# Phase-two scheduling of the Mamba-style mixer: PSUM pool used by the chunk-state update, and the point at which each y half-chunk is evacuated and gated

A Trainium2 kernel in raw Bass, reviewed for correctness before it was run.

## The reference

~~~python
import numpy as np
import jax
import jax.numpy as jnp
def _softmax(x, axis=-1):
    return jax.nn.softmax(x, axis=axis)
def _gelu(x):
    return jax.nn.gelu(x, approximate=True)
def _silu(x):
    return jax.nn.silu(x)
def _sigmoid(x):
    return jax.nn.sigmoid(x)
def _layernorm(x, axis=-1, eps=1e-05):
    m = jnp.mean(x, axis=axis, keepdims=True)
    v = jnp.var(x, axis=axis, keepdims=True)
    return (x - m) / jnp.sqrt(v + eps)
def _scatter_add(tgt, idx, src, axis=0):
    return tgt.at[idx].add(src)
def _segment_sum(src, seg, n):
    return jax.ops.segment_sum(src, seg, n)
kernel_name = 'mk_seq_postln_d1_jaxref_r4_0d8c9d'
def setup_inputs(seed: int=0):
    np.random.seed(seed)
    _w = jnp.asarray
    def _L0_attn_setup():
        import jax, jax.numpy as jnp
        import numpy as np
        D_MODEL = 512
        D_STATE = 128
        D_CONV = 4
        EXPAND = 2
        D_HEAD = 64
        D_INNER = EXPAND * D_MODEL
        N_HEADS = D_INNER // D_HEAD
        CONV_DIM = D_INNER + 2 * D_STATE
        D_IN_PROJ = 2 * D_INNER + 2 * D_STATE + N_HEADS
        CHUNK = 64
        EPS = 1e-05
        def _forward(u, W_in, conv_w, conv_b, dt_bias, A_log, Dp, norm_w, W_out):
            b, l, _ = u.shape
            zxbcdt = u @ W_in.T
            z = zxbcdt[..., :D_INNER]
            xBC = zxbcdt[..., D_INNER:D_INNER + CONV_DIM]
            dt = zxbcdt[..., D_INNER + CONV_DIM:]
            xpad = jnp.pad(xBC, ((0, 0), (D_CONV - 1, 0), (0, 0)))
            xBC = sum((xpad[:, w:w + l, :] * conv_w[:, w] for w in range(D_CONV))) + conv_b
            xBC = jax.nn.silu(xBC)
            x = xBC[..., :D_INNER]
            Bm = xBC[..., D_INNER:D_INNER + D_STATE]
            Cm = xBC[..., D_INNER + D_STATE:]
            dt = jax.nn.softplus(dt + dt_bias)
            A = -jnp.exp(A_log)
            c = l // CHUNK
            dtc = dt.reshape(b, c, CHUNK, (h_ := N_HEADS))
            dA_cs = jnp.cumsum(dtc * A, axis=2)
            xc = x.reshape(b, c, CHUNK, N_HEADS, D_HEAD)
            Bc = Bm.reshape(b, c, CHUNK, D_STATE)
            Cc = Cm.reshape(b, c, CHUNK, D_STATE)
            mask = jnp.tril(jnp.ones((CHUNK, CHUNK), bool))
            diff = dA_cs[:, :, :, None, :] - dA_cs[:, :, None, :, :]
            L = jnp.exp(jnp.where(mask[None, None, :, :, None], diff, -jnp.inf))
            CB = jnp.einsum('bcin,bcjn->bcij', Cc, Bc)
            M = CB[..., None] * L * dtc[:, :, None, :, :]
            y_diag = jnp.einsum('bcijh,bcjhp->bcihp', M, xc)
            decay_last = jnp.exp(dA_cs[:, :, -1:, :] - dA_cs)
            states = jnp.einsum('bcsh,bcsn,bcshp->bchpn', decay_last * dtc, Bc, xc)
            chunk_decay = jnp.exp(dA_cs[:, :, -1, :])
            def step(s, inp):
                st, dec = inp
                return (s * dec[:, :, None, None] + st, s)
            s0 = jnp.zeros((b, N_HEADS, D_HEAD, D_STATE), u.dtype)
            _, prev = jax.lax.scan(step, s0, (states.transpose(1, 0, 2, 3, 4), chunk_decay.transpose(1, 0, 2)))
            prev = prev.transpose(1, 0, 2, 3, 4)
            y_off = jnp.einsum('bcin,bchpn,bcih->bcihp', Cc, prev, jnp.exp(dA_cs))
            y = y_diag + y_off + Dp[None, None, None, :, None] * xc
            y = y.reshape(b, l, D_INNER)
            yg = y * jax.nn.silu(z)
            yg = yg * jax.lax.rsqrt(jnp.mean(yg * yg, axis=-1, keepdims=True) + EPS)
            y = yg * norm_w
            return y @ W_out.T
        key = jax.random.key(seed)
        ks = jax.random.split(key, 8)
        B, L = (2, 1024)
        u = jax.random.normal(ks[0], (B, L, D_MODEL), jnp.float32)
        W_in = 0.02 * jax.random.normal(ks[1], (D_IN_PROJ, D_MODEL), jnp.float32)
        conv_w = 0.1 * jax.random.normal(ks[2], (CONV_DIM, D_CONV), jnp.float32)
        conv_b = jnp.zeros((CONV_DIM,), jnp.float32)
        dt = jnp.exp(jax.random.uniform(ks[3], (N_HEADS,)) * (np.log(0.1) - np.log(0.001)) + np.log(0.001))
        dt = jnp.clip(dt, 0.0001, None)
        dt_bias = dt + jnp.log(-jnp.expm1(-dt))
        A_log = jnp.log(jax.random.uniform(ks[4], (N_HEADS,), minval=1.0, maxval=16.0))
        Dp = jnp.ones((N_HEADS,), jnp.float32)
        norm_w = jnp.ones((D_INNER,), jnp.float32)
        W_out = 0.02 * jax.random.normal(ks[5], (D_MODEL, D_INNER), jnp.float32)
        return {'u': u, 'W_in': W_in, 'conv_w': conv_w, 'conv_b': conv_b, 'dt_bias': dt_bias, 'A_log': A_log, 'Dp': Dp, 'norm_w': norm_w, 'W_out': W_out}
    _L0_attn_in = _L0_attn_setup()
    def _L0_ffn_setup():
        import jax, jax.numpy as jnp
        import numpy as np
        D_MODEL = 512
        D_EXPERT = 2048
        EPS = 1e-08
        def ternary_quant(w):
            scale = jnp.mean(jnp.abs(w)) + EPS
            q = jnp.clip(jnp.round(w / scale), -1.0, 1.0) * scale
            return w + jax.lax.stop_gradient(q - w)
        key = jax.random.key(seed)
        k_x, k_up, k_gate, k_down = jax.random.split(key, 4)
        std_in = 1.0 / np.sqrt(D_MODEL)
        std_exp = 1.0 / np.sqrt(D_EXPERT)
        return {'x': jax.random.normal(k_x, (4, 512, D_MODEL), dtype=jnp.float32), 'W_up': jax.random.normal(k_up, (D_EXPERT, D_MODEL), dtype=jnp.float32) * std_in, 'W_gate': jax.random.normal(k_gate, (D_EXPERT, D_MODEL), dtype=jnp.float32) * std_in, 'W_down': jax.random.normal(k_down, (D_MODEL, D_EXPERT), dtype=jnp.float32) * std_exp}
    _L0_ffn_in = _L0_ffn_setup()
    _d = {'L0_attn_u': _L0_attn_in['u'], 'L0_attn_W_in': _L0_attn_in['W_in'], 'L0_attn_conv_w': _L0_attn_in['conv_w'], 'L0_attn_conv_b': _L0_attn_in['conv_b'], 'L0_attn_dt_bias': _L0_attn_in['dt_bias'], 'L0_attn_A_log': _L0_attn_in['A_log'], 'L0_attn_Dp': _L0_attn_in['Dp'], 'L0_attn_norm_w': _L0_attn_in['norm_w'], 'L0_attn_W_out': _L0_attn_in['W_out'], 'L0_ffn_W_up': _L0_ffn_in['W_up'], 'L0_ffn_W_gate': _L0_ffn_in['W_gate'], 'L0_ffn_W_down': _L0_ffn_in['W_down']}
    _x0 = _d['L0_attn_u']
    _d['L0_attn_u'] = jax.random.normal(jax.random.fold_in(jax.random.key(seed), 1), (4, 1024, 512), dtype=_x0.dtype)
    del _x0
    return _d
def reference(L0_attn_u, L0_attn_W_in, L0_attn_conv_w, L0_attn_conv_b, L0_attn_dt_bias, L0_attn_A_log, L0_attn_Dp, L0_attn_norm_w, L0_attn_W_out, L0_ffn_W_up, L0_ffn_W_gate, L0_ffn_W_down):
    def _L0_attn_ref(u, W_in, conv_w, conv_b, dt_bias, A_log, Dp, norm_w, W_out):
        import jax, jax.numpy as jnp
        import numpy as np
        D_MODEL = 512
        D_STATE = 128
        D_CONV = 4
        EXPAND = 2
        D_HEAD = 64
        D_INNER = EXPAND * D_MODEL
        N_HEADS = D_INNER // D_HEAD
        CONV_DIM = D_INNER + 2 * D_STATE
        D_IN_PROJ = 2 * D_INNER + 2 * D_STATE + N_HEADS
        CHUNK = 64
        EPS = 1e-05
        def _forward(u, W_in, conv_w, conv_b, dt_bias, A_log, Dp, norm_w, W_out):
            b, l, _ = u.shape
            zxbcdt = u @ W_in.T
            z = zxbcdt[..., :D_INNER]
            xBC = zxbcdt[..., D_INNER:D_INNER + CONV_DIM]
            dt = zxbcdt[..., D_INNER + CONV_DIM:]
            xpad = jnp.pad(xBC, ((0, 0), (D_CONV - 1, 0), (0, 0)))
            xBC = sum((xpad[:, w:w + l, :] * conv_w[:, w] for w in range(D_CONV))) + conv_b
            xBC = jax.nn.silu(xBC)
            x = xBC[..., :D_INNER]
            Bm = xBC[..., D_INNER:D_INNER + D_STATE]
            Cm = xBC[..., D_INNER + D_STATE:]
            dt = jax.nn.softplus(dt + dt_bias)
            A = -jnp.exp(A_log)
            c = l // CHUNK
            dtc = dt.reshape(b, c, CHUNK, (h_ := N_HEADS))
            dA_cs = jnp.cumsum(dtc * A, axis=2)
            xc = x.reshape(b, c, CHUNK, N_HEADS, D_HEAD)
            Bc = Bm.reshape(b, c, CHUNK, D_STATE)
            Cc = Cm.reshape(b, c, CHUNK, D_STATE)
            mask = jnp.tril(jnp.ones((CHUNK, CHUNK), bool))
            diff = dA_cs[:, :, :, None, :] - dA_cs[:, :, None, :, :]
            L = jnp.exp(jnp.where(mask[None, None, :, :, None], diff, -jnp.inf))
            CB = jnp.einsum('bcin,bcjn->bcij', Cc, Bc)
            M = CB[..., None] * L * dtc[:, :, None, :, :]
            y_diag = jnp.einsum('bcijh,bcjhp->bcihp', M, xc)
            decay_last = jnp.exp(dA_cs[:, :, -1:, :] - dA_cs)
            states = jnp.einsum('bcsh,bcsn,bcshp->bchpn', decay_last * dtc, Bc, xc)
            chunk_decay = jnp.exp(dA_cs[:, :, -1, :])
            def step(s, inp):
                st, dec = inp
                return (s * dec[:, :, None, None] + st, s)
            s0 = jnp.zeros((b, N_HEADS, D_HEAD, D_STATE), u.dtype)
            _, prev = jax.lax.scan(step, s0, (states.transpose(1, 0, 2, 3, 4), chunk_decay.transpose(1, 0, 2)))
            prev = prev.transpose(1, 0, 2, 3, 4)
            y_off = jnp.einsum('bcin,bchpn,bcih->bcihp', Cc, prev, jnp.exp(dA_cs))
            y = y_diag + y_off + Dp[None, None, None, :, None] * xc
            y = y.reshape(b, l, D_INNER)
            yg = y * jax.nn.silu(z)
            yg = yg * jax.lax.rsqrt(jnp.mean(yg * yg, axis=-1, keepdims=True) + EPS)
            y = yg * norm_w
            return y @ W_out.T
        return _forward(u, W_in, conv_w, conv_b, dt_bias, A_log, Dp, norm_w, W_out)
    def _L0_ffn_ref(x, W_up, W_gate, W_down):
        import jax, jax.numpy as jnp
        import numpy as np
        D_MODEL = 512
        D_EXPERT = 2048
        EPS = 1e-08
        def ternary_quant(w):
            scale = jnp.mean(jnp.abs(w)) + EPS
            q = jnp.clip(jnp.round(w / scale), -1.0, 1.0) * scale
            return w + jax.lax.stop_gradient(q - w)
        wu = ternary_quant(W_up)
        wg = ternary_quant(W_gate)
        wd = ternary_quant(W_down)
        up = jnp.einsum('bsd,ed->bse', x, wu)
        gate = jnp.einsum('bsd,ed->bse', x, wg)
        hidden = jax.nn.silu(up) * gate
        return jnp.einsum('bse,de->bsd', hidden, wd)
    x = L0_attn_u
    x = _layernorm(x + _L0_attn_ref(x, L0_attn_W_in, L0_attn_conv_w, L0_attn_conv_b, L0_attn_dt_bias, L0_attn_A_log, L0_attn_Dp, L0_attn_norm_w, L0_attn_W_out), axis=-1)
    x = _layernorm(x + _L0_ffn_ref(x, L0_ffn_W_up, L0_ffn_W_gate, L0_ffn_W_down), axis=-1)
    return x
_drawn_inputs = setup_inputs
def setup_inputs(seed=0):
    import zlib
    import numpy as np
    out = dict(_drawn_inputs(seed))
    spreads = {'L0_attn_conv_b': (0.0, 0.1), 'L0_attn_Dp': (1.0, 0.2), 'L0_attn_norm_w': (1.0, 0.2)}
    factors = {}
    for name, (base, spread) in spreads.items():
        noise = np.random.default_rng([zlib.crc32(name.encode()), seed]).standard_normal(out[name].shape)
        drawn = base * np.exp(spread * noise) if base else spread * noise
        out[name] = jnp.asarray(drawn.astype(out[name].dtype))
    for name, factor in factors.items():
        out[name] = (out[name] * factor).astype(out[name].dtype)
    return out
~~~

## The kernel before

This version passed the check below.

Parts that the change does not touch are left out, as marked.

~~~python
from contextlib import ExitStack
from itertools import cycle
import concourse.bass as bass
from concourse import mybir
ALU = mybir.AluOpType
ACT = mybir.ActivationFunctionType
AX = mybir.AxisListType
F32 = mybir.dt.float32
F16 = mybir.dt.float16
F8 = mybir.dt.float8e4
RED = bass.bass_isa.ReduceOp
P = 128
U_TOP = 1024.0
W_TOP = 256.0
A_GAIN = 256.0
A_FLOOR = -60000.0
NORM_GAIN = 1024.0
HID_GAIN = 1.0 / 8.0
LN_EPS = 1e-5
RMS_EPS = 1e-5
QUANT_EPS = 1e-8
TINY = 1e-30
class Line:
    def __init__(self, clock, eng, sem, step=1):
        self.clock, self.eng, self.sem, self.step = clock, eng, sem, step
        self.count = 0
        self.seen = {}
        clock.lines.append(self)
    def did(self, ins):
        ins.then_inc(self.sem, self.step)
        self.count += self.step
        return (self.clock.epoch, self, self.count)
# ... lines 33 to 54 left out
def drain(*steps):
    total = max(n for _, n in steps)
    done = [0] * len(steps)
    for k in range(1, total + 1):
        for i, (gen, n) in enumerate(steps):
            while done[i] < (k * n + total - 1) // total:
                next(gen, None)
                done[i] += 1
def build(nc, u, uT, W_inT, conv_w, conv_b, dt_bias, A_log, Dp, norm_w, W_outT, W_upT, W_gateT, W_downT, out):
    B, L, D = u.shape
    DI = W_outT.shape[0]
    H = Dp.shape[0]
    CD = conv_w.shape[0]
    NS = (CD - DI) // 2
    HD = DI // H
    DE = W_upT.shape[1]
    DP = W_inT.shape[1]
    TAPS = conv_w.shape[1]
    HALO = TAPS - 1
    T = 512
    NT = B * L // T
    NC = T // P
    KD = D // P
    CT = CD // P
    XT = DI // P
    ET = DE // P
    EH = ET // 2
    ZW = DI // T
    HB = T // HD
    HQ = T // P
    assert L == 2 * T and NS == P and DI % T == 0 and D == T and HD * 2 == P
    clock = Clock()
    with ExitStack() as ctx:
        def sb(name, shape, dt=F32):
            return ctx.enter_context(nc.sbuf_tensor(name, shape, dt))
# ... lines 90 to 111 left out
        BT = sb("BT", [P, T])
        CTt = sb("CTt", [P, T])
        Btok = sb("Btok", [P, NC, P])
        xtok = sb("xtok", [P, NC, DI])
        S = sb("S", [P, DI])
# ... lines 117 to 125 left out
        WORK = 11272
# ... lines 127 to 149 left out
        am, at = cut(at, [4, DI], F16)
        xs, at = cut(at, [DI])
        yd, at = cut(at, [DI])
        at = max(at, mixer_end)
# ... lines 154 to 156 left out
        y, at = cut(at, [DI])
        zs2, at = cut(at, [2, DI])
        yT, at = cut(at, [2 * XT, P], F16)
        assert at <= WORK
        Wstage, _ = cut(0, [KD, DP])
        psM = [ctx.enter_context(nc.psum_tensor(f"psM{i}", [P, T], F32)) for i in range(4)]
        psF = [ctx.enter_context(nc.psum_tensor(f"psF{i}", [P, T], F32)) for i in range(4)]
        sems = []
        def line(eng, name, step=1):
            s = ctx.enter_context(nc.semaphore(name))
            sems.append(s)
            return Line(clock, eng, s, step)
        PE = line(nc.tensor, "pe_done")
        V = line(nc.vector, "dve_done")
        A = line(nc.scalar, "act_done")
        G = line(nc.gpsimd, "pool_done")
        LU = line(nc.sync, "uT_loaded", 16)
        LR = [line(nc.sync, f"u_loaded{c}", 16) for c in range(NC)]
        ST = [line(nc.sync, f"y_stored{c}", 16) for c in range(NC)]
        LS = line(nc.sync, "small_loaded", 16)
        LW = [line(nc.sync, f"w_loaded{i}", 16) for i in range(4)]
        SP = Line(clock, nc.sync, ctx.enter_context(nc.semaphore("sp_unused")))
        def barrier():
# ... lines 180 to 184 left out
            clock.turn()
        psM_turn, psF_turn = cycle(range(4)), cycle(range(4))
        am_turn = cycle(range(2))
        fth_turn, fp_turn, fh_turn, stage_turn = cycle(range(2)), cycle(range(2)), cycle(range(2)), cycle(range(2))
        psM_read, psF_read = [None] * 4, [None] * 4
        pre_read, acc_read, tnh_read, am_read = [None] * 2, [None] * 4, [None] * 2, [None] * 2
        fth_read, fp_read, fh_read, stage_read = [None] * 2, [None] * 2, [None] * 2, [None] * 2
        IN_INV, OUT_INV, UP_T, FS = (wsc[:, i:i + 1] for i in range(4))
# ... lines 193 to 205 left out
        def absmax_scale(src, top, out_inv, col):
            m = V.did(nc.vector.tensor_reduce(tmp[col], src, AX.X, ALU.max, apply_absolute_value=True))
            G.wait(m)
            m = G.did(nc.gpsimd.partition_all_reduce(tmp[col + 1], tmp[col], P, RED.max))
# ... lines 210 to 221 left out
        def setup():
# ... lines 223 to 251 left out
            for k in range(KD):
                V.wait(mk["W_inT", k])
                V.did(nc.vector.tensor_reduce(sums[:, k:k + 1], Wstage[:, k, :], AX.X, ALU.max,
                                              apply_absolute_value=True))
            V.wait(V.now())
            r = absmax_scale(sums[:, 0:KD], W_TOP, IN_INV, 0)
# ... lines 258 to 271 left out
        XH = XT // 2
        def out_weights():
            V.wait(mk["W_outT"])
            for x in range(XT):
                row = stageO[x // XH][:, x % XH, :]
                m = V.did(nc.vector.tensor_scalar(row, row, nw[:, x:x + 1], None, ALU.mult))
            yield
            V.wait(m)
            for i in range(2):
                m = V.did(nc.vector.tensor_reduce(tmp[4 + i], stageO[i], AX.XY, ALU.max, apply_absolute_value=True))
            V.wait(m)
            r = absmax_scale(wsc[:, 14:16], W_TOP * NORM_GAIN, OUT_INV, 2)
            V.wait(r)
            r = V.did(nc.vector.tensor_scalar(tmp[2], tmp[2], 1.0 / NORM_GAIN, None, ALU.mult))
            yield
            for a in range(0, XT, 2):
                src = stageO[a // XH][:, a % XH:a % XH + 2, :].rearrange("p x d -> p (x d)")
                hi, lo = (Wout[:, i, a:a + 2, :].rearrange("p x d -> p (x d)") for i in range(2))
                m = split(hi, lo, src, tmp[2], r)
                yield
            mk["Wout"] = list(m)
        def ffn_weights():
# ... lines 294 to 308 left out
            for n, (mat, piece) in enumerate(every):
                s, m = load(mat, piece)
                A.wait(m)
                stage_read[s] = A.did(nc.scalar.activation(stage[:, s, :], stage[:, s, :], ACT.Abs,
                                                           accum_out=sums[:, n:n + 1]))
                yield
            V.wait(A.now())
            m = V.did(nc.vector.tensor_reduce(sum3, sums.rearrange("p (m n) -> p m n", m=3), AX.X, ALU.add))
            G.wait(m)
            m = G.did(nc.gpsimd.partition_all_reduce(tot3, sum3, P, RED.add))
            yield
            V.wait(m)
            m = V.did(nc.vector.tensor_scalar(tot3, tot3, 1.0 / (DE * D), QUANT_EPS, ALU.mult, ALU.add))
            V.wait(m)
            V.did(nc.vector.tensor_scalar(wsc[:, 4:7], tot3, 0.5, None, ALU.mult))
# ... lines 324 to 330 left out
            for n, (mat, piece) in enumerate(every):
# ... lines 332 to 337 left out
                before = (dst, stage[:, s, :], s, thr[mat], m)
                yield
            finish_sign(*before)
            mk["ffnW"] = V.now()
# ... lines 342 to 345 left out
        def other_weights():
            out = out_weights()
            for _ in ffn_weights():
                next(out, None)
                yield
        def tile_scalars(par):
            q = sc[:, par, :]
            return [q[:, i:i + 1] for i in range(5)] + [q[:, 5:5 + CT]]
        def scale_u(par):
            umax, uall, su, comb, half, w_last = tile_scalars(par)
            V.wait(mk["uT"])
            m = V.did(nc.vector.tensor_reduce(umax, uTf[:, :, :], AX.XY, ALU.max, apply_absolute_value=True))
            G.wait(m)
            m = G.did(nc.gpsimd.partition_all_reduce(uall, umax, P, RED.max))
            yield
            V.wait(m)
            m = V.did(nc.vector.tensor_scalar(uall, uall, TINY, None, ALU.max))
# ... lines 363 to 366 left out
            mk["su"] = V.did(nc.vector.tensor_scalar(su, su, U_TOP, None, ALU.mult))
            V.did(nc.vector.tensor_scalar(half, comb, 0.5, None, ALU.mult))
            mk["comb", par] = V.did(nc.vector.tensor_scalar(w_last, cw[:, :, HALO], comb, None, ALU.mult))
            yield
        def split_u(par):
            su = tile_scalars(par)[2]
# ... lines 373 to 377 left out
            mk["uTs"] = parts
        def project(bank, cols, tok, n, width, channels_out):
            for k in range(KD):
                for wi, ui in ((0, 0), (0, 1), (1, 0)):
                    w = Win[:, wi, k, cols:cols + width]
                    x = uTs[:, ui, k, tok:tok + n]
                    slip()
                    i = nc.tensor.matmul(bank, w if channels_out else x, x if channels_out else w,
                                         start=(k == 0 and wi == ui), stop=(k == KD - 1 and wi == 1))
            return PE.did(i)
        def mixer_in(par, fresh):
            pre_turn, acc_turn, tnh_turn = cycle(range(2)), cycle(range(4)), cycle(range(2))
            umax, uall, su, comb, half, w_last = tile_scalars(par)
            if fresh:
                G.wait(mk.get("S_read"), mk.get("S_done"), *(mk.get(("halo", ct)) for ct in range(CT)))
                m = mk["halo_clear"] = G.did(nc.gpsimd.memset(halo[:, :, :], 0.0))
                mk["S_done"] = G.did(nc.gpsimd.memset(S[:, :], 0.0))
                G.wait(m, mk["S_done"])
            def project_dt():
                PE.wait(mk["uTs"])
                b = next(psM_turn)
                bank = psM[b]
                PE.wait(psM_read[b])
                for c in range(NC):
                    p = project(bank[:, c * H:(c + 1) * H], DI + CD, c * P, P, H, False)
# ... lines 403 to 407 left out
                raw, low, e, s2, q2, pl, dt, a, dldt, s_ = d
                def step(ins):
                    V.wait(V.did(ins))
                v = nc.vector
                V.wait(p, mk["negA"], mk.get("dt_read"), mk["comb", par])
                step(v.scalar_tensor_tensor(by_chunk(raw), by_chunk(bank[:, 0:NC * H]), comb, bc(dtb[:, :]),
                                            ALU.mult, ALU.add))
                psM_read[b] = [V.now()]
                step(v.tensor_scalar(low, raw, -1.0, None, ALU.mult))
                step(v.tensor_tensor(low, low, raw, ALU.min))
                A.wait(V.now())
                V.wait(A.did(nc.scalar.activation(e, low, ACT.Exp)))
                step(v.tensor_scalar(s_, e, 2.0, None, ALU.add))
                step(v.reciprocal(s_, s_))
                step(v.tensor_tensor(s_, s_, e, ALU.mult))
                step(v.tensor_tensor(q2, s_, s_, ALU.mult))
                yield
                step(v.tensor_scalar(pl, q2, 1.0 / 15, None, ALU.mult))
                for odd in (13, 11, 9, 7, 5, 3):
                    step(v.scalar_tensor_tensor(pl, pl, 1.0 / odd, q2, ALU.add, ALU.mult))
                step(v.scalar_tensor_tensor(pl, pl, 1.0, s_, ALU.add, ALU.mult))
                step(v.tensor_scalar(pl, pl, 2.0, None, ALU.mult))
                step(v.scalar_tensor_tensor(dt, raw, 0.0, pl, ALU.max, ALU.add))
                step(v.tensor_tensor(by_chunk(a), by_chunk(dt), bc(negA[:, :]), ALU.mult))
                step(v.tensor_scalar(low, a, A_GAIN, A_FLOOR, ALU.mult, ALU.max))
# ... lines 433 to 436 left out
            def decays():
                a, dldt, dt = dts[:, 7, :], dts[:, 8, :], dts[:, 6, :]
                PE.wait(mk["a16"], mk["const"])
                b = next(psM_turn)
                bank = psM[b]
                PE.wait(psM_read[b])
                for i, w in enumerate((tri_le, tri_gt, ones)):
                    p = PE.did(nc.tensor.matmul(bank[:, i * NC * H:(i + 1) * NC * H], w[:, :], a,
                                                start=True, stop=True))
                A.wait(p, mk.get("dec_read"))
                m = A.did(nc.scalar.activation(dec[:, :, :].rearrange("p s n -> p (s n)"), bank[:, 0:3 * NC * H],
                                               ACT.Exp))
                psM_read[b] = [m]
                V.wait(m)
                mk["dec"] = [m, V.did(nc.vector.tensor_tensor(dldt, dec[:, 1, :], dt, ALU.mult))]
# ... lines 452 to 454 left out
            LAST = len(order) + 3
            for n in range(LAST):
                if n < len(order):
                    ct = order[n]
                    PE.wait(mk["uTs"], mk["Win"])
                    b = next(psM_turn)
                    bank = psM[b]
                    PE.wait(psM_read[b])
                    p = project(bank[:, :], DI + ct * P, 0, T, P, True)
                    s = next(pre_turn)
                    A.wait(pre_read[s])
# ... lines 466 to 470 left out
                    m2 = A.did(nc.scalar.activation(acc[:, r, :], bank[:, :], ACT.Identity,
                                                    scale=w_last[:, ct:ct + 1], bias=cb[:, ct:ct + 1]))
                    psM_read[b] = [m1, m2]
                    live[n] = dict(s=s, r=r, m=[m1, m2])
                if 0 <= n - 1 < len(order):
# ... lines 476 to 480 left out
                    for tap in range(HALO - 1, -1, -1):
                        m = V.did(nc.vector.scalar_tensor_tensor(acc[:, w["r"], :], pre[:, w["s"], 1 + tap:1 + tap + T],
                                                                 cw[:, ct, tap:tap + 1], acc[:, w["r"], :],
                                                                 ALU.mult, ALU.add))
                        V.wait(m)
                    pre_read[w["s"]] = [m, mk["halo", ct]]
# ... lines 487 to 490 left out
                if 0 <= n - 2 < len(order):
# ... lines 492 to 501 left out
                    m = V.did(nc.vector.scalar_tensor_tensor(dst, tnh[:, w["t"], :], 1.0, acc[:, w["r"], :],
                                                             ALU.add, ALU.mult))
                    tnh_read[w["t"]] = [m]
                    acc_read[w["r"]] = [m]
# ... lines 506 to 508 left out
                if 0 <= n - 3 < len(order):
                    ct, w = order[n - 3], live[n - 3]
                    if ct != XT + 1:
                        PE.wait(w["silu"], mk["const"])
                        src = BT[:, :] if ct == XT else acc[:, w["r"], :]
                        b = next(psM_turn)
                        bank = psM[b]
                        PE.wait(psM_read[b])
                        for c in range(NC):
                            i = nc.tensor.transpose(bank[:, c * P:(c + 1) * P], src[:, c * P:(c + 1) * P], ident[:, :])
                        p = PE.did(i)
                        if ct != XT:
                            acc_read[w["r"]] = mk["acc_turned"] = p
                        dst = Btok[:, :, :] if ct == XT else xtok[:, :, ct * P:(ct + 1) * P]
                        A.wait(p, mk.get("Btok_read") if ct == XT else mk.get("xtok_read"))
                        m = A.did(nc.scalar.activation(dst, bank[:, :].rearrange("p (c n) -> p c n", c=NC), ACT.Copy))
                        psM_read[b] = [m]
                        mk["Btok" if ct == XT else "xtok"] = m
                if n in (8, 9):
                    next(dt_steps, None)
                if n == 11:
                    decays()
                yield
        slipping = []
        def slip():
            if slipping:
                next(slipping[0], None)
        def hand_over(*marks):
            for ln in (V, A, G):
                ln.wait(*marks)
        def heads(v, n):
            return v.rearrange("p (h d) -> p h d", h=n)
        HG = DI // P
        HW = T // HD
        halves = [slice(w * T, (w + 1) * T) for w in range(DI // T)]
        def cb_product(c):
            tok = slice(c * P, (c + 1) * P)
            b = next(psM_turn)
            PE.wait(psM_read[b], mk["BT"], mk["CT"])
            p = PE.did(nc.tensor.matmul(psM[b][:, 0:P], BT[:, tok], CTt[:, tok], start=True, stop=True))
            mk["BT_read"] = p
            V.wait(p, mk["const"])
            mk["CBm"] = V.did(nc.vector.tensor_tensor(CBm[:, :], psM[b][:, 0:P], tri_le[:, :], ALU.mult))
            psM_read[b] = mk["CBm"]
        def mask_a(c, g):
            s = next(am_turn)
            G.wait(am_read[s], mk["a16"])
            for part in range(2):
                av = a16[:, part, c * H + g * HG:c * H + (g + 1) * HG]
                m = G.did(nc.gpsimd.tensor_tensor(am[:, 2 * s + part, :].rearrange("p (h i) -> p h i", h=HG),
                                                  av.unsqueeze(2).broadcast_to([P, HG, P]),
                                                  tri_le16[:, :].unsqueeze(1).broadcast_to([P, HG, P]), ALU.mult))
            mk["am", g] = (s, m)
            mk["a16_read"] = m
        def scale_x(c):
            ch = slice(c * H, (c + 1) * H)
            V.wait(mk["xtok"], mk["dec"], mk.get("xdt_read"))
            mk["xdt"] = V.did(nc.vector.tensor_tensor(heads(xdt, H), heads(xtok[:, c, :], H),
                                                      dts[:, 6, ch].unsqueeze(2).broadcast_to([P, H, HD]), ALU.mult))
            mk["xtok_read"] = mk["dt_read"] = [mk["xdt"], mk["yd"]]
        def scale_x_state(c):
            ch = slice(c * H, (c + 1) * H)
            G.wait(mk["xtok"], mk["dec"], mk.get("xs_read"), mk.get("yd_read"))
            mk["xs"] = G.did(nc.gpsimd.tensor_tensor(heads(xs, H), heads(xtok[:, c, :], H),
                                                     dts[:, 8, ch].unsqueeze(2).broadcast_to([P, H, HD]), ALU.mult))
            mk["yd"] = G.did(nc.gpsimd.tensor_tensor(heads(yd, H), heads(xtok[:, c, :], H),
                                                     dskip[:, :].unsqueeze(2).broadcast_to([P, H, HD]), ALU.mult))
        def gate(c, par, w):
            half = sc[:, par, 4:5]
            zw = zs2[:, c % 2, halves[w]]
            b = next(psM_turn)
            PE.wait(psM_read[b], mk["uTs"])
            p = project(psM[b][:, :], w * T, c * P, P, T, False)
            mk["uTs_read"] = p
            A.wait(p, mk.get(("zs_read", c % 2)))
            m = A.did(nc.scalar.activation(zw, psM[b][:, :], ACT.Tanh, scale=half))
            V.wait(m)
            mk["zs", c, w] = V.did(nc.vector.scalar_tensor_tensor(zw, zw, 1.0, psM[b][:, :], ALU.add, ALU.mult))
            psM_read[b] = mk["zs", c, w]
        def decay(c):
            for r in range(H // HQ):
                s, m = mk["am", r * HQ // HG]
                b = next(psF_turn)
                PE.wait(psF_read[b], m, mk["const"])
                lo = (r * HQ % HG) * P
                for part in range(2):
                    ins = nc.tensor.matmul(psF[b][:, :], tri_gt16[:, :], am[:, 2 * s + part, lo:lo + T],
                                           start=part == 0, stop=part == 1)
                p = PE.did(ins)
                am_read[s] = p
                Lq = Lm[:, r * HQ:(r + 1) * HQ, :]
                A.wait(p, mk.get("L_read"))
                e = A.did(nc.scalar.activation(Lq, psF[b][:, :].rearrange("p (h i) -> p h i", h=HQ), ACT.Exp,
                                               scale=1.0 / A_GAIN))
                psF_read[b] = e
                V.wait(e, mk["CBm"])
                mk["L", r] = V.did(nc.vector.tensor_tensor(Lq, Lq, CBm[:, :].unsqueeze(1).broadcast_to([P, HQ, P]),
                                                           ALU.mult))
        def y_state(c):
            for w, cols in enumerate(halves):
                b = next(psM_turn)
                PE.wait(psM_read[b], mk["S_done"], mk["CT"])
                p = PE.did(nc.tensor.matmul(psM[b][:, :], CTt[:, c * P:(c + 1) * P], S[:, cols],
                                            start=True, stop=True))
                mk["S_read"] = mk["CT_read"] = p
                grow = dec[:, 0, c * H + w * HW:c * H + (w + 1) * HW]
                V.wait(p, mk.get("y_read"))
                m = V.did(nc.vector.tensor_tensor(heads(y[:, cols], HW), heads(psM[b][:, :], HW),
                                                  grow.unsqueeze(2).broadcast_to([P, HW, HD]), ALU.mult))
                psM_read[b] = m
                mk["y_off", w] = mk["dec_read"] = m
        def new_state(c):
            G.wait(mk["S_read"], mk["S_done"], mk["dec"])
            sd = G.did(nc.gpsimd.tensor_tensor(heads(S[:, :], H), heads(S[:, :], H),
                                               dec[:, 2, c * H:(c + 1) * H].unsqueeze(2).broadcast_to([P, H, HD]),
                                               ALU.mult))
            for cols in halves:
                b = next(psM_turn)
                PE.wait(psM_read[b], mk["xs"], mk["Btok"])
                p = PE.did(nc.tensor.matmul(psM[b][:, :], Btok[:, c, :], xs[:, cols], start=True, stop=True))
                mk["xs_read"] = mk["Btok_read"] = p
                V.wait(p, sd)
                mk["S_done"] = V.did(nc.vector.tensor_tensor(S[:, cols], S[:, cols], psM[b][:, :], ALU.add))
                psM_read[b] = mk["S_done"]
            mk["dec_read"] = [mk["dec_read"], sd]
        def add_skip():
            for w, cols in enumerate(halves):
                G.wait(mk["y_off", w], mk["yd"])
                mk["y_sum", w] = mk["yd_read"] = G.did(nc.gpsimd.tensor_tensor(y[:, cols], y[:, cols], yd[:, cols],
                                                                               ALU.add))
        def y_chunk(c, par, w, carrier):
            half, cols = sc[:, par, 4:5], halves[w]
            b = next(psM_turn)
            done = []
            def products():
                PE.wait(psM_read[b], mk["xdt"])
                for h in range(w * HW, (w + 1) * HW):
                    PE.wait(mk["L", h // HQ])
                    ins = nc.tensor.matmul(psM[b][:, (h - w * HW) * HD:(h - w * HW + 1) * HD], Lm[:, h, :],
                                           xdt[:, h * HD:(h + 1) * HD], start=True, stop=True)
                    if h == (w + 1) * HW - 1:
                        done.append(PE.did(ins))
                    yield
            slipping.append(products())
            if carrier:
                carrier()
            run(slipping.pop())
            p = mk["L_read"] = mk["xdt_read"] = done[0]
            V.wait(p, mk["y_sum", w])
            m = V.did(nc.vector.tensor_tensor(y[:, cols], y[:, cols], psM[b][:, :], ALU.add))
            psM_read[b] = m
            V.wait(m, mk["zs", c, w])
            mk["y"] = V.did(nc.vector.scalar_tensor_tensor(y[:, cols], y[:, cols], half, zs2[:, c % 2, cols],
                                                           ALU.mult, ALU.mult))
            mk["zs_read", c % 2] = mk["y"]
        def rms(c, par):
            ss, r = st[:, par, c, 0:1], st[:, par, c, 1:2]
            A.wait(mk["y"], mk.get("yT_read"))
            squares = yT[:, 0:XT, :].rearrange("p x n -> p (x n)")
            m = A.did(nc.scalar.activation(squares, y, ACT.Square, accum_out=ss))
            G.wait(m)
            m = G.did(nc.gpsimd.tensor_scalar(r, ss, 1.0 / DI, RMS_EPS, ALU.mult, ALU.add))
            G.wait(m)
            m = G.did(nc.gpsimd.tensor_tensor(r, r, minus_half[:, :], ALU.pow))
            A.wait(m)
            for w, cols in enumerate(halves):
                mk["yn", w] = A.did(nc.scalar.activation(y[:, cols], y[:, cols], ACT.Copy, scale=r))
        def row_stats(c, par, col, h):
            s6, mv, r, nm = (st[:, par, c, a:b] for a, b in ((col, col + 6), (14, 16), (12, 13), (13, 14)))
            V.wait(h)
            m = V.did(nc.vector.bn_stats(s6, x1[:, c, :]))
            V.wait(m)
            m = V.did(nc.vector.bn_aggr(mv, s6))
            G.wait(m)
            m = G.did(nc.gpsimd.tensor_scalar(r, mv[:, 1:2], LN_EPS, None, ALU.add))
            G.wait(m)
            m = G.did(nc.gpsimd.tensor_tensor(r, r, minus_half[:, :], ALU.pow))
            G.wait(m)
            return G.did(nc.gpsimd.tensor_scalar(nm, mv[:, 0:1], r, -1.0, ALU.mult, ALU.mult))
        def normalise(c, par, stats):
            r, nm = st[:, par, c, 12:13], st[:, par, c, 13:14]
            A.wait(stats)
            return A.did(nc.scalar.activation(x1[:, c, :], x1[:, c, :], ACT.Identity, bias=nm, scale=r))
        def turn_y(c):
            XB = T // P
            for w in range(XT // XB):
                b = next(psM_turn)
                PE.wait(psM_read[b], mk["yn", w])
                for x in range(XB):
                    ins = nc.tensor.transpose(psM[b][:, x * P:(x + 1) * P], y[:, (XB * w + x) * P:(XB * w + x + 1) * P],
                                              ident[:, :])
                p = PE.did(ins)
                mk["y_read"] = p
                hi, lo = (yT[:, i * XT + XB * w:i * XT + XB * w + XB, :].rearrange("p x n -> p (x n)")
                          for i in range(2))
                A.wait(p, mk.get("yT_read"))
                m = A.did(nc.scalar.activation(hi, psM[b][:, :], ACT.Copy, scale=NORM_GAIN))
                V.wait(m)
                mk["yT", w] = V.did(nc.vector.scalar_tensor_tensor(lo, psM[b][:, :], NORM_GAIN, hi,
                                                                   ALU.mult, ALU.subtract))
                psM_read[b] = mk["yT", w]
        def load_res(t, c):
            LR[c % 2].wait(mk.get(("res_read", c % 2)))
            mk["res", c] = LR[c % 2].did(nc.sync.dma_start(res[:, c % 2, :], u_v[:, t, c, :]))
        def project_out(c, par):
            b = next(psM_turn)
            PE.wait(psM_read[b], mk["Wout"])
            for x in range(XT):
                PE.wait(mk["yT", x // (T // P)])
                for yi, wi in ((0, 0), (0, 1), (1, 0)):
                    ins = nc.tensor.matmul(psM[b][:, :], yT[:, yi * XT + x, :], Wout[:, wi, x, :],
                                           start=(x == 0 and yi == wi), stop=(x == XT - 1 and yi == 1))
            p = PE.did(ins)
            mk["yT_read"] = p
            V.wait(p, mk["res", c], mk.get(("stored", c)))
            h = V.did(nc.vector.scalar_tensor_tensor(x1[:, c, :], psM[b][:, :], OUT_INV, res[:, c % 2, :],
                                                     ALU.mult, ALU.add))
            psM_read[b] = h
            mk["res_read", c % 2] = h
            mk["x1_stats", c] = row_stats(c, par, 2, h)
        def turn_x1(c):
            b = next(psM_turn)
            PE.wait(psM_read[b], mk["x1", c])
            for k in range(KD):
                ins = nc.tensor.transpose(psM[b][:, k * P:(k + 1) * P], x1[:, c, k * P:(k + 1) * P], ident[:, :])
            p = PE.did(ins)
            hi, lo = (x1T[:, i, :, c * P:(c + 1) * P] for i in range(2))
            bv = psM[b][:, :].rearrange("p (k n) -> p k n", k=KD)
            A.wait(p, mk.get("x1T_read"))
            m = A.did(nc.scalar.activation(hi, bv, ACT.Copy, scale=NORM_GAIN))
            V.wait(m)
            l = V.did(nc.vector.scalar_tensor_tensor(lo, bv, NORM_GAIN, hi, ALU.mult, ALU.subtract))
            psM_read[b] = l
            mk["x1T_new", c] = l
        def ffn_up(half):
            live = {}
            for n in range(EH + 1):
                if n < EH:
                    e = half * EH + n
                    PE.wait(mk["x1T"], mk.get("ffnW"))
                    ps = []
                    for Wm in (Wup, Wgate):
                        b = next(psF_turn)
                        bank = psF[b]
                        PE.wait(psF_read[b])
                        for k in range(KD):
                            for i in range(2):
                                ins = nc.tensor.matmul(bank[:, :], Wm[:, k, e * P:(e + 1) * P], x1T[:, i, k, :],
                                                       start=(k == 0 and i == 0), stop=(k == KD - 1 and i == 1))
                        ps.append((bank, b, PE.did(ins)))
                    mk["x1T_read"] = ps[1][2]
                    (Ub, ub, up), (Gb, gb, gp) = ps
                    t = next(fth_turn)
                    A.wait(fth_read[t])
                    A.wait(up)
                    m = A.did(nc.scalar.activation(fth[:, t, :], Ub[:, :], ACT.Tanh, scale=UP_T))
                    live[n] = (t, m, Ub, ub, Gb, gb, gp)
                if n >= 1:
                    t, m, Ub, ub, Gb, gb, gp = live[n - 1]
                    q = next(fp_turn)
                    V.wait(fp_read[q])
                    V.wait(m)
                    m = V.did(nc.vector.scalar_tensor_tensor(fp[:, q, :], fth[:, t, :], 1.0, Ub[:, :],
                                                             ALU.add, ALU.mult))
                    fth_read[t] = [m]
                    psF_read[ub] = [m]
                    f = next(fh_turn)
                    V.wait(fh_read[f])
                    V.wait(m, gp)
                    m = V.did(nc.vector.scalar_tensor_tensor(fh[:, f, :], fp[:, q, :],
                                                             0.5 * HID_GAIN / NORM_GAIN ** 2, Gb[:, :],
                                                             ALU.mult, ALU.mult))
                    fp_read[q] = [m]
                    psF_read[gb] = [m]
                    A.wait(m, mk.get("hid_read"))
                    h = A.did(nc.scalar.activation(hid[:, 0, n - 1, :], fh[:, f, :], ACT.Copy))
# ... lines 785 to 788 left out
                    mk["hid", n - 1] = [h, l]
                yield
        def ffn_down(half, c):
            b = next(psF_turn)
            bank = psF[b]
            PE.wait(psF_read[b])
            for n in range(EH):
                PE.wait(mk["hid", n])
                for i in range(2):
                    slip()
                    ins = nc.tensor.matmul(bank[:, :], hid[:, i, n, c * P:(c + 1) * P], Wdown[:, half * EH + n, :],
                                           start=(n == 0 and i == 0), stop=(n == EH - 1 and i == 1))
            p = PE.did(ins)
            mk["hid_read"] = p
            V.wait(p, mk["x1", c])
            m = V.did(nc.vector.scalar_tensor_tensor(x1[:, c, :], bank[:, :], FS, x1[:, c, :], ALU.mult, ALU.add))
            psF_read[b] = [m]
            mk["x1", c] = m
        def ffn_last(c, par):
# ... lines 808 to 813 left out
        def ffn_first():
            mk["x1T"] = [mk.get(("x1T_new", c)) for c in range(NC)]
            yield from ffn_up(0)
            for c in range(NC):
                ffn_down(0, c)
                yield
            yield from ffn_up(1)
        def run(gen):
            for _ in gen:
# ... lines 823 to 903 left out
        def tile(par, mixer_t, ffn_t, inputs, early):
            if early:
                load_uT(mixer_t + 1, mk["uTs"])
            ffn = ffn_first()
            hand_over(mk["L_read"])
            next(inputs)
            drain((inputs, MIXER_STEPS - EARLY - 1), (ffn, FFN_STEPS - 4))
            phase2(par, mixer_t, ffn_t, ffn, early)
        MIXER_STEPS = CT + 3
        EARLY = 7
        FFN_STEPS = 2 * (EH + 1) + NC
# ... lines 915 to 920 left out
        weights = other_weights()
        drain((mixer_in(0, True), MIXER_STEPS), (weights, 15))
        odd = mixer_in(1, False)
        phase2(0, 0, None, iter(()), odd, weights)
        run(weights)
        barrier()
        with nc.Fori(0, NT // 2 - 1) as i:
            even, next_odd = mixer_in(0, True), mixer_in(1, False)
            tile(1, 2 * i + 1, 2 * i, odd, even)
            tile(0, 2 * i + 2, 2 * i + 1, even, next_odd)
# ... lines 931 to 938 left out
_INS = ["u", "uT", "W_inT", "conv_w", "conv_b", "dt_bias", "A_log", "Dp", "norm_w", "W_outT", "W_upT", "W_gateT",
        "W_downT"]
def kernel(**inputs):
# ... lines 942 to 964 left out
    for name in _INS:
        a = np.ascontiguousarray(rows[name])
        arrays[f"in_{name}"] = a
        args.append(nc.dram_tensor(f"in_{name}", a.shape, _mybir.dt.from_np(a.dtype), kind="ExternalInput").ap())
    args.append(nc.dram_tensor("out_y", u.shape, _mybir.dt.from_np(u.dtype), kind="ExternalOutput").ap())
# ... lines 970 to 973 left out
~~~

## The change

The state update in `new_state` takes its two matmul banks from the `psF` pool, which phase two uses less, so that the projections, gates and y products keep the `psM` banks. In `y_chunk` the evacuation and gating of a half-chunk move into the `products()` generator. They are issued as soon as the eighth head product is issued, inside the carrier's matmul stream, instead of after the whole carrier. VectorE can then start on y earlier, and the `psM` bank comes free sooner.

~~~diff
--- before.py
+++ after.py
@@ -622,15 +622,15 @@
             sd = G.did(nc.gpsimd.tensor_tensor(heads(S[:, :], H), heads(S[:, :], H),
                                                dec[:, 2, c * H:(c + 1) * H].unsqueeze(2).broadcast_to([P, H, HD]),
                                                ALU.mult))
             for cols in halves:
-                b = next(psM_turn)
-                PE.wait(psM_read[b], mk["xs"], mk["Btok"])
-                p = PE.did(nc.tensor.matmul(psM[b][:, :], Btok[:, c, :], xs[:, cols], start=True, stop=True))
+                b = next(psF_turn)
+                PE.wait(psF_read[b], mk["xs"], mk["Btok"])
+                p = PE.did(nc.tensor.matmul(psF[b][:, :], Btok[:, c, :], xs[:, cols], start=True, stop=True))
                 mk["xs_read"] = mk["Btok_read"] = p
                 V.wait(p, sd)
-                mk["S_done"] = V.did(nc.vector.tensor_tensor(S[:, cols], S[:, cols], psM[b][:, :], ALU.add))
-                psM_read[b] = mk["S_done"]
+                mk["S_done"] = V.did(nc.vector.tensor_tensor(S[:, cols], S[:, cols], psF[b][:, :], ALU.add))
+                psF_read[b] = mk["S_done"]
             mk["dec_read"] = [mk["dec_read"], sd]
         def add_skip():
             for w, cols in enumerate(halves):
                 G.wait(mk["y_off", w], mk["yd"])
@@ -638,30 +638,28 @@
                                                                                ALU.add))
         def y_chunk(c, par, w, carrier):
             half, cols = sc[:, par, 4:5], halves[w]
             b = next(psM_turn)
-            done = []
             def products():
                 PE.wait(psM_read[b], mk["xdt"])
                 for h in range(w * HW, (w + 1) * HW):
                     PE.wait(mk["L", h // HQ])
                     ins = nc.tensor.matmul(psM[b][:, (h - w * HW) * HD:(h - w * HW + 1) * HD], Lm[:, h, :],
                                            xdt[:, h * HD:(h + 1) * HD], start=True, stop=True)
-                    if h == (w + 1) * HW - 1:
-                        done.append(PE.did(ins))
-                    yield
+                    if h + 1 < (w + 1) * HW:
+                        yield
+                p = mk["L_read"] = mk["xdt_read"] = PE.did(ins)
+                V.wait(p, mk["y_sum", w])
+                m = V.did(nc.vector.tensor_tensor(y[:, cols], y[:, cols], psM[b][:, :], ALU.add))
+                psM_read[b] = m
+                V.wait(m, mk["zs", c, w])
+                mk["y"] = V.did(nc.vector.scalar_tensor_tensor(y[:, cols], y[:, cols], half, zs2[:, c % 2, cols],
+                                                               ALU.mult, ALU.mult))
+                mk["zs_read", c % 2] = mk["y"]
             slipping.append(products())
             if carrier:
                 carrier()
             run(slipping.pop())
-            p = mk["L_read"] = mk["xdt_read"] = done[0]
-            V.wait(p, mk["y_sum", w])
-            m = V.did(nc.vector.tensor_tensor(y[:, cols], y[:, cols], psM[b][:, :], ALU.add))
-            psM_read[b] = m
-            V.wait(m, mk["zs", c, w])
-            mk["y"] = V.did(nc.vector.scalar_tensor_tensor(y[:, cols], y[:, cols], half, zs2[:, c % 2, cols],
-                                                           ALU.mult, ALU.mult))
-            mk["zs_read", c % 2] = mk["y"]
         def rms(c, par):
             ss, r = st[:, par, c, 0:1], st[:, par, c, 1:2]
             A.wait(mk["y"], mk.get("yT_read"))
             squares = yT[:, 0:XT, :].rearrange("p x n -> p (x n)")
~~~

## The check

The check is the build for the chip, then a run in the instruction-level simulator with its race detector on. The run must end, and the outputs must be finite and agree with the reference within bounds. The ways it can end:

A. it passes
B. a data race: two accesses to the same memory (SBUF, PSUM or DRAM) that nothing orders, a PSUM bank conflict among them
C. a semaphore race: a wait that different increments can meet, or an increment or clear that is not ordered with a wait and can change what the wait sees
D. deadlock or hang: instructions wait on each other for ever, whether the build finds the cycle, the simulator stops, or the run times out
E. NaN or inf turns up in an output or on the way
F. wrong values: finite, but they differ from the reference by more than the check allows
G. a read of memory that was never written or still holds another tile's data, or an access out of bounds
H. the build refuses the kernel: no space, an operand or instruction that the hardware rules do not allow, or a check of the builder such as low-precision accumulation
I. the chip stops the program with an error

## The review, before the run

**Generator mechanics.** `HW = 512 // 64 = 8` heads per half. The old generator yielded 8 times. The new one yields 7 times, and the eighth resume issues the last matmul, `PE.did(ins)` and the VectorE tail.
- `project` slips 4 × 3 = 12 times and `ffn_down` slips 8 × 2 = 16 times, so the tail normally lands inside the carrier.
- Later slips hit `next(slipping[0], None)` on an exhausted generator, which is harmless.
- With no carrier, or a short one, `run(slipping.pop())` issues the rest.
- `p`, `m` and `ins` are locals of the generator. `b`, `c`, `w`, `half` and `cols` are stable closures. The tail calls no `slip()`, so it cannot re-enter itself.

**y bank.** PE writes `psM[b]`. VectorE reads it after `V.wait(p, mk["y_sum", w])`, and `psM_read[b] = m` is now recorded earlier than before. The carrier accumulates in another bank. `start=True` clears written-bits only in its own bank, as the Trainium skill's PSUM page states, so interleaving cannot damage the carrier's group.

**Marks the tail reads earlier.** The tail needs `mk["y_sum", w]` and `mk["zs", c, w]` before the carrier finishes.
- If the carrier were `gate(c, par, w)` itself, the `zs` mark would be missing or stale. The double buffer `zs2[:, c % 2, ...]` and the per-parity `zs_read` fit a carrier that gates chunk c+1, which writes the other parity.
- `add_skip` must precede `y_chunk`. Nothing visible makes it part of a carrier.

**Marks the tail sets earlier.** `L_read`, `xdt_read`, `y` and `zs_read` are all marks of instructions already issued. `mk["y"]` no longer covers the carrier's own VectorE work. The visible consumers (`rms`, the `zs_read` wait in `gate`) need only y and the old gate half, so they lose nothing.

**new_state on psF.** The order is `PE.wait(psF_read[b], ...)`, a full 512-column matmul with `start=True`, `V.wait(p, sd)`, the add, then `psF_read[b] = mk["S_done"]`. The bank's reader is issued before the next bank is taken. `decay` leaves a bare mark in `psF_read`, and the FFN leaves a list. Both forms already pass through `wait` elsewhere. The shape is one 2 KiB bank, as before.

**Least trusted place: psF while `ffn_up` has a step open.** `ffn_up` leaves two banks open between yields: `psF_read[ub]` and `psF_read[gb]` are set only in the next step.
- `tile` drains `FFN_STEPS - 4` = 22 − 4 = 18 steps, which is 9 + 4 + 5. Phase two therefore starts with n = 4 of the second half open and four steps left.
- A `new_state` before those steps end would shift the rotation, so that the next `ffn_up` step would wait on an old mark and could overwrite a live bank.
- `decay` already has this constraint. It takes `H // HQ` = 4 banks, the whole pool, so the passing version must finish the FFN steps before `decay(0)`.
- `new_state(0)` is unsafe only if it comes before `decay(0)` and between those steps. The phase-two body is not shown. The natural order is decay, then y_state, then new_state.
- `ffn_down` takes and evacuates its bank in one call. The only work slipped into it uses `psM`.

**Bank rotation.** Two fewer `psM` turns per chunk change which VectorE mark PE waits on. An aliased work buffer ordered only through that chain would now race. The visible buffers (S, xs, Btok, Lm, xdt, y, yT, zs2, am) all have explicit marks, directly or through one hop.

**Deadlock and semaphores.** Every wait names an increment already issued in trace order, so issue order is a valid schedule. No semaphore is added, each line's increments stay in program order, and the increment totals are unchanged. No PSUM bank is left open in the mixer at the loop edge.

**Numerics.** Operands, dtypes and the order of additions are the same.

Chances: A 80%, B 9%, C 1%, D 2%, E 1%, F 4%, G 1%, H 2%, I 0%.

Forecast: A

## The result

The version failed with a data race.

~~~text
RaceCondition: Single-core race (core 0)
WRITE(CBm) without proper synchronization with prior op READ(CBm) which is DVE instruction #145, but this WRITE is only synchronized with DVE instructions through #140.
Prior Instruction I-820 : DVE TensorTensor wait:S[act_done]>=70 out=[dt.float32@work_set+6664:[[11272, 128], [1, 512]]] in=[dt.float32@work_set+6664:[[11272, 128], [1, 512]], dt.float32@CBm_set:[[128, 128], [0, 4], [1, 128]]] op=AluOpType.mult  update:S[dve_done]++1
Current Instruction I-855 : DVE TensorTensor wait:S[pe_done]>=38 out=[dt.float32@CBm_set:[[128, 128], [1, 128]]] in=[dt.float32@psM2_set:[[512, 128], [1, 128]], dt.float32@tri_le_set:[[128, 128], [1, 128]]] op=AluOpType.mult  update:S[dve_done]++1
~~~

## The repair

A later version passed the same check. Against the failing version:

~~~diff
--- before.py
+++ after.py
@@ -541,19 +541,19 @@
         HG = DI // P
         HW = T // HD
         halves = [slice(w * T, (w + 1) * T) for w in range(DI // T)]
         def cb_product(c):
             tok = slice(c * P, (c + 1) * P)
             b = next(psM_turn)
             PE.wait(psM_read[b], mk["BT"], mk["CT"])
             p = PE.did(nc.tensor.matmul(psM[b][:, 0:P], BT[:, tok], CTt[:, tok], start=True, stop=True))
             mk["BT_read"] = p
-            V.wait(p, mk["const"])
+            V.wait(p, mk["const"], *(mk.get(("L", r)) for r in range(H // HQ)))
             mk["CBm"] = V.did(nc.vector.tensor_tensor(CBm[:, :], psM[b][:, 0:P], tri_le[:, :], ALU.mult))
             psM_read[b] = mk["CBm"]
         def mask_a(c, g):
             s = next(am_turn)
             G.wait(am_read[s], mk["a16"])
             for part in range(2):
                 av = a16[:, part, c * H + g * HG:c * H + (g + 1) * HG]
                 m = G.did(nc.gpsimd.tensor_tensor(am[:, 2 * s + part, :].rearrange("p (h i) -> p h i", h=HG),
                                                   av.unsqueeze(2).broadcast_to([P, HG, P]),
~~~

## Why

The fault is a write-after-read on `CBm` that no wait orders directly. Both instructions run on VectorE. The reader is the multiply in `decay`, `mk["L", r] = V.did(nc.vector.tensor_tensor(Lq, Lq, CBm[:, :].unsqueeze(1)...`. The writer is the next chunk's `mk["CBm"] = V.did(...)` in `cb_product`. Before it writes, `cb_product` waits only with `V.wait(p, mk["const"])`. The marks `mk["L", r]` exist, but that wait does not name them.

The checker does not count queue order on VectorE as synchronisation. The write therefore knows of earlier VectorE instructions through `p`, which knows of them through what PE had waited for, and through VectorE's own earlier waits, none of which in the printed code names an L mark. The useful link was `PE.wait(psM_read[b], ...)`: the bank that the rotation happens to give carries a VectorE mark.

One count fits the message. It assumes that the PE semaphore and the `psM` rotation start fresh at `mixer_in(0, True)`, and that chunk 0 makes its calls in the order listed below.

- `mixer_in` does 10 channel projections, 4 dt projections, 9 transposes and 3 decay matmuls, which gives 26 PE increments. It takes 10 + 1 + 9 + 1 = 21 `psM` turns, so the next bank is 1.
- Chunk 0 then adds 1 increment for `cb_product`, 2 for the gates, 4 for `decay`, 2 for `y_state` and 2 for `new_state`, reaching 37. The next `cb_product` is increment 38, as in `S[pe_done]>=38`.
- In the failing version these calls take `psM` banks 1, 2, 3 and then 0, 1. `new_state` takes none, so the next `cb_product` gets bank 2, as in `psM2_set`.

On this count the last reader of bank 2 is a gate's evacuation, issued before the L multiplies. That agrees with "only synchronized with DVE instructions through #140" while the read is #145. `new_state` adds nothing, since its `psF_read[b]` holds the ScalarE mark `e` from `decay`.

On the same count, in the passing version `new_state` took banks 2 and 3. The next `cb_product` took bank 0, whose last reader was the first half of `y_state`. With `y_state` issued after `decay`, that mark lies behind all four L multiplies, so waiting on it covered them by accident. Moving `new_state` to `psF` shifted the rotation by two and removed the cover.

The repair adds `*(mk.get(("L", r)) for r in range(H // HQ))` to the VectorE wait. The write now waits for all four multiplies that read `CBm`, whichever bank is drawn. `mk.get` allows the first trip, when no such marks exist. This cures the missing dependency and does not hide it. It cannot deadlock, because the multiplies precede the write on the same queue.

The repair leaves both parts of the change in place. The move of the y evacuation into `products()` plays no part on this count, since no `y_chunk` increment falls before 38. `products()` itself waits on `mk["L", h // HQ]`, so the two `y_chunk` calls of a chunk, once complete, would have given PE all four marks.

The evidence does not settle the exact order of calls inside `phase2`. Whether reverting `new_state` alone would pass is not run.

## On a chip

Probably only the checker objects: the Trainium skill's PSUM page calls VectorE's queue strict FIFO, and on the count above the `y_state` and `new_state` evacuations lie between the reader and the writer. The skill's VectorE page warns that same-engine read-after-write needs a wait, but it reports no measurement of a write after a read, so harm on a chip is neither shown nor ruled out.

## The review in hindsight

The review found the mechanism and then closed it too early. Under "Bank rotation" it wrote that an "aliased work buffer ordered only through that chain would now race". It then declared "The visible buffers (S, xs, Btok, Lm, xdt, y, yT, zs2, am) all have explicit marks, directly or through one hop."

`CBm` is missing from that list, and in the printed code it is the one buffer rewritten for each chunk whose write waits on no mark of its readers. The code showed it: `cb_product` writes `CBm` after `V.wait(p, mk["const"])`, `decay` reads it and stores `mk["L", r]`, and no `CBm_read` mark or wait on L stands in `cb_product`. The many waits of VectorE on its own marks, such as `V.wait(m)` between two vector operations, showed that queue order alone is not relied on here.

The suspicion about rotation was also worded for an aliased buffer, although a plain single buffer is equally exposed. The place named as least trusted, `psF` during `ffn_up`, was not where it failed. The review gave B 9% and forecast A.

## What to carry to other kernels

When a change moves work between rotating bank pools, later users of the old pool may draw a different bank and inherit a different mark. List every tensor that is rewritten, single- or multi-buffered, and for each write name the wait that covers its last readers, including readers on the same engine. If the only cover is a bank's `psM_read` mark, add an explicit wait on the readers' marks, as the repair did for `CBm`.
